# A change to a kernel

A Trainium2 kernel in raw Bass. Each change is traced through the code before it is run; then its result is given, and at the end why.

## The inputs

From the reference program:

~~~python
kernel_name = 'mk_adj_preln_d4_adj_r2_2770e9'
~~~

The reference program's inputs, by name, type and shape:

~~~text
x: float32 [16, 512, 128]
adj: float32 [512, 512]
L0_gnn_alpha_train: float32 [512]
L0_gnn_w: float32 [128, 128]
L0_gnn_d: float32 [128]
L0_gnn_fc_in_w: float32 [128, 128]
L0_gnn_fc_in_b: float32 [128]
L1_gnn_W1: float32 [128, 128]
L1_gnn_b1: float32 [128]
L1_gnn_W2: float32 [128, 128]
L1_gnn_b2: float32 [128]
L2_gnn_W1: float32 [256, 128]
L2_gnn_b1: float32 [256]
L2_gnn_g1: float32 [256]
L2_gnn_be1: float32 [256]
L2_gnn_W2: float32 [128, 256]
L2_gnn_b2: float32 [128]
L2_gnn_g2: float32 [128]
L2_gnn_be2: float32 [128]
L3_gnn_Wg0: float32 [128, 128]
L3_gnn_bg0: float32 [128]
L3_gnn_Wg1: float32 [128, 128]
L3_gnn_bg1: float32 [128]
L3_gnn_Wih: float32 [4, 512, 128]
L3_gnn_Whh: float32 [4, 512, 128]
L3_gnn_bih: float32 [4, 512]
L3_gnn_bhh: float32 [4, 512]
~~~

## The kernel

This version passes the check below. Parts that the changes do not touch are left out, as marked.

~~~python
from contextlib import ExitStack, contextmanager
import numpy as np
import concourse.bass as bass
from concourse import mybir
F32 = mybir.dt.float32
U32 = mybir.dt.uint32
ALU = mybir.AluOpType
ACT = mybir.ActivationFunctionType
AX = mybir.AxisListType
ds = bass.ds
P = 128
NB = 16
N = 512
KB = N // P
D = 128
# ... lines 16 to 88 left out
        for part, needs in enumerate(parts):
# ... lines 90 to 131 left out
        elif kind in ("y1", "y2"):
# ... lines 133 to 159 left out
class Chain:
    def __init__(self, eng, sem):
        self.eng, self.sem, self.n = eng, sem, 0
    def go(self, ins):
        ins.then_inc(self.sem, 1)
        self.n += 1
    def step(self, ins):
        self.go(ins)
        self.wait()
    def mark(self, ins):
        self.go(ins)
        return self.n
    def need(self, n):
        self.eng.wait_ge(self.sem, n)
    def wait(self):
        if self.n:
            self.eng.wait_ge(self.sem, self.n)
    def restart(self):
        self.wait()
        self.eng.sem_clear(self.sem)
        self.n = 0
# ... lines 181 to 186 left out
def build(nc, t, out):
    with ExitStack() as ctx:
# ... lines 189 to 192 left out
        X = sb("X", [P, NB, KB, D])
        H = sb("H", [P, NB, KB, D])
        C = sb("C", [P, NB * N])
        Ct = C[:, :].rearrange("p (b n) -> p b n", b=NB)
        Cn = C[:, :].rearrange("p (b k d) -> p b k d", b=NB, k=KB)
        WK = sb("WK", [P, 2 * KB, N])
        A = WK[:, 0:KB, :]
        below = WK[:, KB:2 * KB, :]
        adjT = sb("adjT", [P, KB, N])
# ... lines 202 to 212 left out
        x0T = sb("x0T", [P, 4, N])
        G = sb("G", [P, EULER, D])
        cols = sb("cols", [P, NCOLS])
        rows = sb("rows", [P, 4, D])
        sm = sb("sm", [P, 64, 4])
        stat = sb("stat", [P, 2, NB, 6])
        lnst = sb("lnst", [P, NB * KB, 6])
        lnmv = sb("lnmv", [P, NB * KB, 2])
        lnc = sb("lnc", [P, 4, NB * KB])
# ... lines 222 to 226 left out
        XYEG = sb("XYEG", [P, 2, KB, 4])
# ... lines 228 to 238 left out
        WT = [sb(f"WT{u}", [P, KB, D])[:, :, :] for u in range(2)]
        rsrow = sb("rsrow", [P, N])
        bn = sb("bn", [P, 16])
        ps = ctx.enter_context(nc.psum_tensor("ps", [P, 8, 512], F32))
        Hf = H[:, :, :, :].rearrange("p b k d -> p (b k d)")
# ... lines 244 to 263 left out
        HS, HS2, AG, HR, OO = (WK[:, 2 * k:2 * k + 2, :] for k in (0, 3, 1, 2, 3))
        RL = WK[:, 2:6, :]
# ... lines 266 to 271 left out
        ST = x0T[:, :, :].rearrange("p q n -> p (q n)")[:, 0:9 * (D + 1)].rearrange("p (k e) -> p k e", k=9)
        DTI = x0T[:, 3, N - D:N]
        w_of = WT
        def r_row(k):
            return (urow, qrow)[k // 4][0:1, (k % 4) * D:(k % 4 + 1) * D]
        S1 = [RR[:, 0, :], srow_u[:]] + [C[:, KB * N + KB * QUADS * ROW + m * N:KB * N + KB * QUADS * ROW + (m + 1) * N] for m in range(2)]
        minus = C[:, 3 * KB * N - P:3 * KB * N]
        def power(i, q):
# ... lines 280 to 292 stand in the diff
                 "m2_in", "m2_ps", "lt_ready", "tri_done", "table_in", "dc_loaded", "table_ps", "table_sb", "w_tile_ps", "w_tile_sb",
                 "x0_ready", "eu_ps", "eu_sb", "x_added",
                 "tri_zeroed", "d0_ps", "x_ready", "e_ready", "xm_ready", "row_ps", "coef_ps", "norm_ready", "root_ready",
# ... lines 296 to 312 stand in the diff
        cell_ready = [sem(f"cell_ready{s}") for s in range(2)]
        cell_tanh = [sem(f"cell_tanh{s}") for s in range(2)]
        hid_ready = [sem(f"hid_ready{s}") for s in range(2)]
# ... lines 316 to 320 left out
        def lstm_view(b0, nbt, p, nw, k):
            v = Ct[:, ds(b0, nbt), 0:nw * p]
# ... lines 323 to 327 left out
        table = lnst[:, :, :].rearrange("p a b -> p (a b)")
# ... lines 329 to 355 left out
        def big_of(f, lv, n=1):
# ... lines 357 to 379 left out
        def _(sp):
            for dst, src in ((A, t["adj"]), (adjT[:], t["adjT"]), (eye[:], t["eye"]), (below, t["below"]),
                             (cols[:], t["cols"]), (wts[:, 0:11, :], t["wts"]), (rows[:], t["rows"]),
                             (same[:], t["same"]), (seat[:], t["seat"])):
                sp.dma_start(dst, src).then_inc(S["loaded"], 16)
            for q in range(3):
                a, b = (0, 6, 11, 16)[q], (0, 6, 11, 16)[q + 1]
                sp.dma_start(X[:, a:b], t["x"][:, a:b]).then_inc(S["loaded"], 16)
            sp.wait_ge(S["ln_in"], 2)
            sp.dma_start(table[:, 0:NEED], t["dc"]).then_inc(S["dc_loaded"], 16)
            sp.wait_ge(S["l1_done"], NB)
            sp.dma_start(WihT, t["wih"]).then_inc(S["lstm_loaded"], 16)
            sp.dma_start(WhhT, t["whh"]).then_inc(S["lstm_loaded"], 16)
            for b in range(0, NB, 4):
                sp.wait_ge(S["out_ready"], b + 4)
                sp.dma_start(out[:, b:b + 4], X[:, b:b + 4]).then_inc(S["stored"], 16)
            sp.wait_ge(S["stored"], 16 * 4)
        @block.tensor
        def _(pe):
# ... lines 399 to 401 left out
            pe.wait_ge(S["loaded"], 16 * LOADS)
# ... lines 403 to 412 left out
            mm(ps[:, 4, 0:D], W["wT"], urow[:, 0:D], start=True, stop=True).then_inc(S["m2_ps"], 1)
# ... lines 414 to 455 left out
            def tile_part(t, part):
# ... lines 457 to 482 left out
                else:
                    stage = int(kind[1])
# ... lines 485 to 584 left out
            def vectors_turned(lv):
                w = width(lv)
                pe.wait_ge(S["vx_ready"] if w < P else S["v_ready"], min(lv, LOCAL - 2) + 1 if w < P else lv + 1)
# ... lines 588 to 594 left out
                m.then_inc(S["vt_ps"], 1)
            def vectors_update(lv):
                pe.wait_ge(S["vt_sb"], lv + 1)
# ... lines 598 to 612 left out
            def merge(lv):
# ... lines 614 to 621 left out
                    vectors_update(lv - 1)
                if lv < LEVELS - 1:
                    pe.wait_ge(S["fl_in"], lv + 1)
                    pe.wait_ge(S["mu_ready"], NEWTON * lv + 1)
# ... lines 626 to 631 stand in the diff
            m.then_inc(S["es_ps"], 1)
            for lv in range(LEVELS):
                merge(lv)
            vectors_turned(LEVELS - 1)
            pe.wait_ge(S["vt_sb"], LEVELS)
# ... lines 637 to 646 left out
            with pe.Fori(0, LOCAL) as l:
# ... lines 648 to 685 left out
            pe.wait_ge(S["ln_out"], NB)
            with pe.Fori(0, NB // 2) as i:
                for s in range(2):
                    pe.wait_ge(S["st1"], 2 * i + s + 1)
# ... lines 690 to 693 left out
                for s in range(2):
                    pe.wait_ge(S["agg_sb"], 2 * i + s + 1)
                    mm(ps[:, 4 * s + 1, :], W["W1"], AG[:, s, :], start=True, stop=True).then_inc(S["h1_ps"], 1)
                for s in range(2):
                    pe.wait_ge(S["h1_sb"], 2 * i + s + 1)
                    for jb in range(KB):
                        m = mm(ps[:, 4 * s + 2, jb * P:(jb + 1) * P], HR[:, s, jb * P:(jb + 1) * P], W["W2"],
# ... lines 701 to 710 left out
            pe.wait_ge(S["ln_out"], 2 * NB)
            with pe.Fori(0, NB // 2) as i:
                for s in range(2):
                    pe.wait_ge(S["st2"], 2 * i + s + 1)
                    for nb in range(KB):
                        m = mm(ps[:, 4 * s, :], HS[:, s, nb * P:(nb + 1) * P], ahT[:, nb, :],
                               start=(nb == 0), stop=(nb == KB - 1))
                    m.then_inc(S["c_agg_ps"], 1)
                for s in range(2):
                    pe.wait_ge(S["c_agg_sb"], 2 * i + s + 1)
                    for h in range(2):
                        m = mm(ps[:, 4 * s + 1 + h, :], W[("l2W1a", "l2W1b")[h]],
                               Ct[:, ds(2 * i + s, 1), :].rearrange("p o n -> p (o n)"), start=True, stop=True)
                    m.then_inc(S["c_y_ps"], 1)
                pe.wait_ge(S["c_y_seen"], 4 * i + 4)
            with pe.Fori(0, NB // 2) as i:
                for s in range(2):
                    for h in range(2):
                        m = mm(ps[:, 4 * s + h, :], W[("l2W1a", "l2W1b")[h]],
                               Ct[:, ds(2 * i + s, 1), :].rearrange("p o n -> p (o n)"), start=True, stop=True)
                    m.then_inc(S["d_y_ps"], 1)
                for s in range(2):
                    pe.wait_ge(S["d_r_sb"], 4 * i + 2 * s + 2)
                    for h in range(2):
                        m = mm(ps[:, 4 * s + 2, :], W[("l2W2a", "l2W2b")[h]], RL[:, 2 * s + h, :],
                               start=(h == 0), stop=(h == 1))
                    m.then_inc(S["d_o_ps"], 1)
                pe.wait_ge(S["d_o_sb"], 4 * i + 4)
            with pe.Fori(0, NB // 2) as i:
                for s in range(2):
                    pe.wait_ge(S["e_sb"], 2 * i + s + 1)
                    for nb in range(KB):
# ... lines 743 to 775 stand in the diff
                turns = NB // nbt // 2
                M = nbt * nw
                if p > 1:
                    for s in range(2):
                        pe.wait_ge(hid_ready[s], base)
                for i in range(turns):
                    for k in range(p):
                        n = i * p + (base + k)
                        done = i * gates_upto(p) + (gates_before(p) + gates_upto(k))
# ... lines 785 to 790 stand in the diff
                                if k == 0:
                                    m.then_inc(gate_ps[s], 1)
                            if k > 0:
# ... lines 794 to 798 left out
            with pe.Fori(0, NB // 2) as i:
                for s in range(2):
                    pe.wait_ge(S["st4"], 2 * i + s + 1)
                    for nb in range(KB):
                        m = turn(ps[:, 4 * s, nb * P:(nb + 1) * P], HS[:, s, nb * P:(nb + 1) * P])
                    m.then_inc(S["out_ps"], 1)
                pe.wait_ge(S["out_ready"], 2 * i + 2)
        @block.gpsimd
        def _(pool):
            def stage(staged, used):
                with pool.Fori(0, NB // 2) as i:
                    for s in range(2):
                        nc.gpsimd.tensor_copy(HS[:, s, :].rearrange("p (k d) -> p k d", k=KB),
                                              H[:, ds(i * 2 + s, 1), :, :].rearrange("p o k d -> p (o k) d"))\
                            .then_inc(staged, 1)
                    pool.wait_ge(used, i * 2 + 2)
            ch = Chain(pool, S["pchain"])
            go, step = ch.go, ch.step
            g_ = nc.gpsimd
            pool.wait_ge(S["loaded"], 16 * LOADS)
            g_.memset(x0T[:, :, :], 0.0).then_inc(S["table_in"], 1)
# ... lines 820 to 841 left out
            def add_into_x(t_):
                g, _, i, _ = tile_of(t_)
                pool.wait_ge(S["eu_sb"], t_ + 1)
                xb = X[:, 4 * g:4 * g + 4, i, :]
                g_.tensor_tensor(xb, xb, B1[:, :, i, :], ALU.add).then_inc(S["x_added"], 1)
# ... lines 847 to 856 left out
            def merge(lv):
# ... lines 858 to 860 left out
                if lv > 0 and w // 2 < P:
                    h, n = w // 2, P // (w // 2)
                    pool.wait_ge(S["v_ready"], lv)
                    if lv > 1:
                        pool.wait_ge(S["vt_ps"], lv - 1)
                    g_.tensor_tensor(MM[:, 2, :].rearrange("p (b n t) -> p b n t", b=KB, n=n),
                                     VVf[:, 0:KB * h].rearrange("p (b t) -> p b t", b=KB).unsqueeze(2).broadcast_to([P, KB, n, h]),
                                     same[:, lv, :].rearrange("p (n t) -> p n t", n=n).unsqueeze(1).broadcast_to([P, KB, n, h]),
                                     ALU.mult).then_inc(S["vx_ready"], 1)
# ... lines 870 to 891 left out
                for it in range(NEWTON):
                    mu, mu2 = MU[it % 2], MU[(it + 1) % 2]
                    pool.wait_ge(S["mu_ready"], NEWTON * lv + it + 1)
                    if it == 0:
                        scaled(K8[:, 0:4], cn["right"], 2e-5, ALU.mult, 1.0 - 1e-5, ALU.add)
                        scaled(K8[:, 4:8], cn["right"], 2e-5, ALU.mult, -1.0 - 1e-5, ALU.add)
                        g_.tensor_tensor(grid(LEf, lv), grid(LEf, lv), col_grid(cn["gap4"], lv), ALU.mult).then_inc(S["le_ready"], 1)
# ... lines 899 to 903 left out
                    g_.tensor_tensor(Q6[:, 3, :], Q6[:, 4, :], Q6[:, 5, :], ALU.mult).then_inc(S["pq_ready"], 1)
                    g_.tensor_tensor(PM8.rearrange("p (s c) -> p s c", s=2), mu.unsqueeze(1).broadcast_to([P, 2, KB]),
                                     signs.rearrange("p (s c) -> p s c", s=2), ALU.mult).then_inc(S["pm_ready"], 1)
                    pool.wait_ge(S["lo_ready"], NEWTON * lv + it + 1)
                    product(M8, L8, K8)
                    product(mu2, L8[:, 0:4], L8[:, 4:8], ALU.subtract)
                    g_.tensor_scalar(mu2, mu2, 0.5, None, ALU.mult).then_inc(S["br_ready"], 1)
# ... lines 911 to 915 left out
                merge(lv)
            pool.wait_ge(S["ln_out"], NB)
            pool.wait_ge(S["ut_sb"], 1)
# ... lines 919 to 926 stand in the diff
                for s in range(2):
                    nc.gpsimd.tensor_copy(HS[:, s, :], Ct[:, ds(i * 2 + s, 1), :].rearrange("p o n -> p (o n)"))\
                        .then_inc(S["st4"], 1)
                pool.wait_ge(S["out_ps"], i * 2 + 2)
        @block.scalar
        def _(act):
            fn = nc.scalar.activation
# ... lines 934 to 948 stand in the diff
            fn(sm[:, 2:4, :], sm[:, 0:2, :], ACT.Sqrt).then_inc(S["pre_sqrt_out"], 1)
            def table_fill():
                act.wait_ge(S["table_in"], 1)
                fn(ST[:, 0, 0:D], W["fc"], ACT.Copy)
                fn(DTI, ident, ACT.Copy, scale=DT)
                fn(ST[:, 0, D:D + 1], wcol["fcb"], ACT.Copy).then_inc(S["table_sb"], 1)
            def table_evict(t):
                act.wait_ge(S["table_ps"], t + 1)
                for a in range((t + 1) // 3 + 1):
                    k0, k1 = 3 * a, min(3 * a + 3, t + 2)
                    m = fn(ST[:, k0:k1, :].rearrange("p k e -> p (k e)"), ps[:, 4 + a, 0:(k1 - k0) * (D + 1)], ACT.Copy)
                m.then_inc(S["table_sb"], 1)
            def table_out():
                act.wait_ge(S["table_ps"], EULER + 1)
                fn(G[:, :, :].rearrange("p k e -> p (k e)"), ps[:, 4:6, :].rearrange("p a e -> p (a e)"), ACT.Copy)
                fn(urow[0:1, :], ps[0:1, 6, :], ACT.Copy)
                fn(qrow[0:1, :], ps[0:1, 7, :], ACT.Copy).then_inc(S["table_sb"], 1)
            table_fill()
            ln_root(0)
            def w_evict(u):
                act.wait_ge(S["w_tile_ps"], u + 1)
                fn(w_of[u % 2], ps[:, 7, :].rearrange("p (k d) -> p k d", k=KB), ACT.Copy).then_inc(S["w_tile_sb"], 1)
            def euler_input(i):
                g, q, h = i // 8, i // 2 % 4, i % 2
                if i == 0:
                    act.wait_ge(S["ln_in"], 2)
                for nb in range(2 * h, 2 * h + 2):
                    c = (4 * g + q) * KB + nb
                    m = fn(B0[:, q, nb, :], X[:, 4 * g + q, nb, :], ACT.Relu, bias=lnc[:, 3, c:c + 1],
                           scale=lnc[:, 2, c:c + 1])
                m.then_inc(S["x0_ready"], 1)
            def euler_evict(t):
                g, kind, j, _ = tile_of(t)
                act.wait_ge(S["eu_ps"], t + 1)
                if kind[0] == "s":
                    if kind == "s2" and j == 0 and g > 0:
                        act.wait_ge(S["x_added"], KB * g)
                    fn(state(kind, j), ps[:, 4 + t % BANKS, :].rearrange("p (b d) -> p b d", b=4), ACT.Copy).then_inc(S["eu_sb"], 1)
                    return
                to = {"L": LM[:, j, :], "L2": L2[:, j, :], "L3": L3[:, j, :], "x0": x0T[:, j, :], "y1": QT[:, j, :], "y2": Y2[j]}[kind]
                fn(to, ps[:, 4 + t % BANKS, :], ACT.Copy).then_inc(S["eu_sb"], 1)
            def reflect(r, j, k):
# ... lines 991 to 1007 left out
                fn(sz[:, k:KB].unsqueeze(2), SI[:, k:KB, 0, 2 * j + 1:2 * j + 2], ACT.Copy, scale=PQ[:, r % 2, 2:3])
                fn(SO[:, k:KB, 2 * j + 1:2 * j + 2], SI[:, k:KB, 0, 2 * j:2 * j + 1], ACT.Copy, scale=PQ[:, r % 2, 2:3])\
# ... lines 1010 to 1012 left out
            def keep(r):
                k, j = r // P, r % PANEL
                fn(ES[:, r - 1, :], PQ[:, r % 2, 1:4], ACT.Copy, scale=-1.0)
                fn(V[:, k:KB, r - 1:r], SI[:, k:KB, 0, 2 * j:2 * j + 1], ACT.Copy).then_inc(S["saved"], 1)
            act.wait_ge(S["tri_zeroed"], 1)
            for p in range(PANELS):
                for r in panel_rows(p):
                    reflect(r, r % PANEL, r // P)
                if p < PANELS - 1:
                    k = (p + 1) * PANEL // P
                    act.wait_ge(S["sit_ps"], p + 1)
                    fn(SIT[:, k * P:N], ps[0:NS, 2, k * P:N], ACT.Copy).then_inc(S["sit_sb"], 1)
            def vectors_turned(lv):
                n = (1, 2, 4)[max(lv - TOP + 1, 0)]
                act.wait_ge(S["vt_ps"], lv + 1)
                if lv < TOP:
                    fn(MM[:, 3, :], ps[:, 2, :], ACT.Copy).then_inc(S["vt_sb"], 1)
                elif lv == TOP:
                    fn(MM[:, 2:4, :], ps[:, 2:4, :], ACT.Copy).then_inc(S["vt_sb"], 1)
                else:
                    fn(MM[:, :, :], ps[:, 0:4, :], ACT.Copy).then_inc(S["vt_sb"], 1)
            def vectors_update(lv):
                act.wait_ge(S["qn_ps"], lv + 1)
                if lv < TOP:
                    blocks16 = flat(QT[:, :, :]).rearrange("p (b n) -> p b n", n=P)[:, 0:16:5, :]
                    fn(blocks16, ps[:, 3, :].rearrange("p (b n) -> p b n", n=P), ACT.Copy).then_inc(S["qn_sb"], 1)
                else:
                    for a in range(2):
                        m = fn(QT[:, 2 * a:2 * a + 2, a * 2 * P:(a + 1) * 2 * P], ps[:, 2 + a, :].rearrange("p (r n) -> p r n", r=2), ACT.Copy)
                    m.then_inc(S["qn_sb"], 1)
            def merge(lv):
                n = KB * seats(lv)
                if lv > 0:
                    vectors_turned(lv - 1)
                act.wait_ge(S["row_ready"], 3 * lv + 3)
                fn(zrow[:, 0:n], ps[:, 1, 0:n], ACT.Copy)
# ... lines 1049 to 1054 stand in the diff
                    act.wait_ge(S["disc_ready"], lv * (NEWTON + 1) + it + 1)
# ... lines 1056 to 1061 stand in the diff
                merge(lv)
            vectors_turned(LEVELS - 1)
            act.wait_ge(S["u_ps"], 1)
            fn(U[:, :, :], ps[:, 0:4, :], ACT.Copy).then_inc(S["z_ready"], 1)
            act.wait_ge(S["x_added"], 4 * KB)
            with act.Fori(0, LOCAL) as l:
                act.wait_ge(S["y_ps"], l + 1)
                fn(XT_[:, 0:2, :], ps[:, 5:7, :], ACT.Copy).then_inc(S["y_sb"], 1)
            for n in range(KB):
                act.wait_ge(S["vtr_ps"], n + 1)
                fn(VTs, ps[:, 7, :], ACT.Copy).then_inc(S["vtr_sb"], 1)
                act.wait_ge(S["wy_ps"], n + 1)
                fn(urow[:], ps[:, 4, :], ACT.Copy).then_inc(S["wy_sb"], 1)
                act.wait_ge(S["w_ps"], n + 1)
                fn(qrow[:], ps[:, 5, :], ACT.Copy).then_inc(S["w_sb"], 1)
            act.wait_ge(S["ut_ps"], 1)
            fn(UT[:, :, :], ps[:, 0:4, :], ACT.Copy).then_inc(S["ut_sb"], 1)
            ln(1)
            with act.Fori(0, NB // 2) as i:
                for s in range(2):
                    act.wait_ge(S["agg_ps"], i * 2 + s + 1)
                    fn(AG[:, s, :], ps[:, 4 * s, :], ACT.Copy).then_inc(S["agg_sb"], 1)
                for s in range(2):
                    act.wait_ge(S["h1_ps"], i * 2 + s + 1)
                    fn(HR[:, s, :], ps[:, 4 * s + 1, :], ACT.Relu, bias=wcol["b1"]).then_inc(S["h1_sb"], 1)
            ln(2)
            with act.Fori(0, NB // 2) as i:
                for s in range(2):
                    act.wait_ge(S["c_agg_ps"], i * 2 + s + 1)
                    fn(Ct[:, ds(i * 2 + s, 1), :].rearrange("p o n -> p (o n)"), ps[:, 4 * s, :], ACT.Copy)\
                        .then_inc(S["c_agg_sb"], 1)
            act.wait_ge(S["bn1_in"], 1)
            fn(bn[:, 4:6], bn[:, 2:4], ACT.Sqrt).then_inc(S["bn1_root"], 1)
            act.wait_ge(S["bn1_in"], 2)
            with act.Fori(0, NB // 2) as i:
                for s in range(2):
                    act.wait_ge(S["d_y_ps"], i * 2 + s + 1)
                    for h in range(2):
                        fn(RL[:, 2 * s + h, :], ps[:, 4 * s + h, :], ACT.Relu, bias=bn[:, 8 + h:9 + h],
                           scale=bn[:, 6 + h:7 + h]).then_inc(S["d_r_sb"], 1)
            act.wait_ge(S["bn2_in"], 1)
            fn(bn[:, 2:3], bn[:, 1:2], ACT.Sqrt).then_inc(S["bn2_root"], 1)
            act.wait_ge(S["bn2_in"], 2)
            with act.Fori(0, NB // 2) as i:
                for s in range(2):
# ... lines 1107 to 1127 stand in the diff
                turns, M = NB // nbt // 2, nbt * nw
                for i in range(turns):
                    for k in range(p):
                        n = i * p + (base + k)
                        done = i * gates_upto(p) + (gates_before(p) + gates_upto(k))
                        for s in range(2):
                            for j, q in enumerate(gate_order(k)):
# ... lines 1135 to 1137 left out
                                fn(gates[s][:, q, 0:M], ps[:, 4 * s + q, 0:M], ACT.Tanh if q == 2 else ACT.Sigmoid,
                                   bias=lbias[:, 4 * (p - 1) + q:4 * (p - 1) + q + 1]).then_inc(gate_sb[s], 1)
# ... lines 1140 to 1143 left out
        def _(dve):
            v = nc.vector
            ch = Chain(dve, S["dchain"])
            go, step = ch.go, ch.step
            tt, ts_, stt = v.tensor_tensor, v.tensor_scalar, v.scalar_tensor_tensor
# ... lines 1149 to 1160 stand in the diff
                inv_root(lnc[:, 2, :], lnc[:, 0, :], lnc[:, 1, :], lnc[:, 3, :])
                stt(lnc[:, 3, :], lnmv[:, :, 0], -1.0, lnc[:, 2, :], ALU.mult, ALU.mult).then_inc(S["ln_in"], 1)
            def inv_root(dst, x, root, tmp):
# ... lines 1164 to 1169 left out
            dve.wait_ge(S["loaded"], 16 * LOADS)
            go(v.tensor_reduce(sm[:, 8, :], A, AX.X, ALU.add))
            go(v.tensor_reduce(sm[:, 9, :], adjT[:, :, :], AX.X, ALU.add))
            for b in range(KB):
                go(ttr(LT[:, b, :], A[:, b, :], eye[:, b, 0:N], sm[:, 10, b:b + 1]))
            ch.wait()
# ... lines 1176 to 1193 left out
            step(tt(A, A, adjT[:, :, :], ALU.add))
# ... lines 1195 to 1197 left out
            ch.wait()
# ... lines 1199 to 1218 left out
            ts_(urow[:, 0:D], W["wT"], xcol[:, 0:1], None, ALU.mult).then_inc(S["m2_in"], 1)
# ... lines 1220 to 1223 left out
            v.tensor_copy(rsrow[:], ps[:, 0, :]).then_inc(S["lt_ready"], 1)
# ... lines 1225 to 1233 left out
            ch.wait()
# ... lines 1235 to 1242 left out
            def reflect(p, r, j, k):
                nb, c, n, last = KB - k, (KB - k) * QUAD, 2 * j, j == PANEL - 1 and p < PANELS - 1
                x, next4, mask = SI[:, k:KB, 0, 2 * j], SI[:, k:KB, :, 2 * j + 2], column(below, k, r)
                y, e, xb, yb, szv = XYEG[:, r % 2, k:KB, 1], XYEG[:, r % 2, k:KB, 2], xm[:, k:KB], ymn[:, k:KB], sz[:, k:KB]
# ... lines 1247 to 1268 left out
                if nb > 1:
# ... lines 1270 to 1272 left out
                    v.tensor_reduce(y, terms, AX.X, ALU.add).then_inc(S["y_ready"], 1)
# ... lines 1274 to 1281 left out
                else:
                    both = XYEG[:, r % 2, k, :].rearrange("p (t s) -> p s t", s=2)[:, 0, :]
                    ch.need(m_prod)
                    v.tensor_reduce(y, terms, AX.X, ALU.add).then_inc(S["y_ready"], 1)
# ... lines 1286 to 1420 left out
            def merge(lv):
# ... lines 1422 to 1521 left out
                for it in range(NEWTON):
# ... lines 1523 to 1533 left out
                    else:
# ... lines 1535 to 1540 left out
                        if it == 0:
                            dve.wait_ge(S["le_ready"], lv + 1)
                        for jb in range(KB):
                            go(ttr(TTf[:, big[jb]], TTf[:, big[jb]], LEf[:, big[jb]], fsum[:, 8 + jb:9 + jb]))
                        ch.wait()
                    dve.wait_ge(S["pq_ready"], i + 1)
# ... lines 1547 to 1549 left out
                    tt(QF[:, 1:3, :], QF[:, 1:3, :], pair(UU), ALU.subtract).then_inc(S["a_ready"], 1)
                    dve.wait_ge(S["a_ready"], i + 1)
# ... lines 1552 to 1555 left out
                    ts_(cn["disc"], cn["disc"], 1e-34, None, ALU.max).then_inc(S["disc_ready"], 1)
                    dve.wait_ge(S["pm_ready"], i + 1)
                    v.copy_predicated(L8, X8.bitcast(U32), PM8).then_inc(S["lo_ready"], 1)
                    step(stt(pair(MK), twice(a), 0.0, pair(zeros_ones), ALU.is_gt, ALU.subtract))
                    dve.wait_ge(S["sqrt_ready"], lv * (NEWTON + 1) + it + 1)
                    dve.wait_ge(S["abs_ready"], i + 1)
# ... lines 1562 to 1566 left out
                    dve.wait_ge(S["br_ready"], i + 1)
# ... lines 1568 to 1570 left out
                    if it < NEWTON - 1:
                        m.then_inc(S["mu_ready"], 1)
                        dve.wait_ge(S["mu_ready"], NEWTON * lv + it + 2)
# ... lines 1574 to 1581 left out
                if lv > 0 and width(lv - 1) < P:
                    dve.wait_ge(S["vx_ready"], lv)
                elif lv > 0:
                    dve.wait_ge(S["vt_ps"], lv)
# ... lines 1586 to 1589 left out
                else:
                    for jb in range(KB):
                        go(ttr(TTf[:, big[jb]], VVf[:, big[jb]], VVf[:, big[jb]], cn["disc"][:, jb:jb + 1]))
                    ch.wait()
                ts_(cn["disc"], cn["disc"], 1e-34, None, ALU.max).then_inc(S["disc_ready"], 1)
                dve.wait_ge(S["sqrt_ready"], (lv + 1) * (NEWTON + 1))
# ... lines 1596 to 1611 left out
                tt(own, own, gone, ALU.add).then_inc(S["v_ready"], 1)
                if lv < LEVELS - 1:
                    dve.wait_ge(S["v_ready"], lv + 1)
# ... lines 1615 to 1618 left out
                    else:
                        for c in range(2):
                            go(tt(grid(TTf[:, c * nb:(c + 1) * nb], lv), grid(VVf, lv), row_grid(ps[:, c, :], lv), ALU.mult))
                        ch.wait()
# ... lines 1623 to 1661 left out
            with dve.Fori(0, NB // 2) as i:
                for s in range(2):
                    dve.wait_ge(S["o_ps"], i * 2 + s + 1)
                    tt(blk(OO[:, s, :]), blk(ps[:, 4 * s + 2, :]), rows[:, 1, :].unsqueeze(1).broadcast_to([P, KB, D]),
                       ALU.add).then_inc(S["o_sb"], 1)
                for s in range(2):
                    dve.wait_ge(S["l1_ps"], i * 2 + s + 1)
                    xb = X[:, ds(i * 2 + s, 1), :, :].rearrange("p o k d -> p (o k d)")
                    tt(xb, xb, ps[:, 4 * s + 3, :], ALU.add).then_inc(S["l1_done"], 1)
            dve.wait_ge(S["l1_done"], NB)
            ln(2)
            with dve.Fori(0, NB // 2) as i:
                for s in range(2):
                    dve.wait_ge(S["c_y_ps"], i * 2 + s + 1)
                    for h in range(2):
                        v.bn_stats(stat[:, h, ds(i * 2 + s, 1), :].rearrange("p o n -> p (o n)"), ps[:, 4 * s + 1 + h, :])\
                            .then_inc(S["c_y_seen"], 1)
            dve.wait_ge(S["c_y_seen"], 2 * NB)
            for h in range(2):
                go(v.bn_aggr(bn[:, 10 + 2 * h:12 + 2 * h], stat[:, h].rearrange("p b n -> p (b n)")))
            ch.wait()
            mean = bn[:, 10:14].rearrange("p (h n) -> p h n", h=2)[:, :, 0]
            var = bn[:, 10:14].rearrange("p (h n) -> p h n", h=2)[:, :, 1]
            ts_(bn[:, 2:4], var, EPS, None, ALU.add).then_inc(S["bn1_in"], 1)
# ... lines 1686 to 1691 left out
            tt(bn[:, 8:10], bn[:, 8:10], wcol["l2be1"], ALU.add).then_inc(S["bn1_in"], 1)
            with dve.Fori(0, NB // 2) as i:
                for s in range(2):
                    dve.wait_ge(S["d_o_ps"], i * 2 + s + 1)
                    v.bn_stats(stat[:, 0, ds(i * 2 + s, 1), :].rearrange("p o n -> p (o n)"), ps[:, 4 * s + 2, :])\
                        .then_inc(S["d_o_sb"], 1)
                    v.tensor_copy(H[:, ds(i * 2 + s, 1), :, :].rearrange("p o k d -> p (o k d)"), ps[:, 4 * s + 2, :])\
                        .then_inc(S["d_o_sb"], 1)
            dve.wait_ge(S["d_o_sb"], 2 * NB)
            step(v.bn_aggr(bn[:, 10:12], stat[:, 0].rearrange("p b n -> p (b n)")))
            ts_(bn[:, 1:2], bn[:, 11:12], EPS, None, ALU.add).then_inc(S["bn2_in"], 1)
            dve.wait_ge(S["bn2_root"], 1)
            inv_root(bn[:, 4:5], bn[:, 1:2], bn[:, 2:3], bn[:, 3:4])
            step(tt(bn[:, 4:5], bn[:, 4:5], wcol["l2g2"], ALU.mult))
            step(tt(bn[:, 5:6], bn[:, 10:11], wcol["l2b2"], ALU.add))
# ... lines 1707 to 1719 stand in the diff
                turns, M = NB // nbt // 2, nbt * nw
                for i in range(turns):
                    for k in range(p):
                        n = i * p + (base + k)
                        done = i * gates_upto(p) + (gates_before(p) + gates_upto(k))
                        for s in range(2):
# ... lines 1726 to 1731 left out
                            else:
                                tt(tmp, gi, gg, ALU.mult).then_inc(S["cell_parts"], 1)
                                dve.wait_ge(gate_sb[s], done + 3)
                                tt(ce, gf, ce, ALU.mult).then_inc(S["cell_parts"], 1)
                                dve.wait_ge(S["cell_parts"], parts_before(p) + i * (4 * (p - 1)) + 4 * (k - 1) + 2 * s + 2)
# ... lines 1737 to 1746 left out
            with dve.Fori(0, NB // 2) as i:
                for s in range(2):
                    dve.wait_ge(S["out_ps"], i * 2 + s + 1)
                    xb = X[:, ds(i * 2 + s, 1), :, :].rearrange("p o k d -> p (o k d)")
                    tt(xb, xb, ps[:, 4 * s, :], ALU.add).then_inc(S["out_ready"], 1)
# ... lines 1752 to 1798 left out
~~~

## The check

Each version is built for the chip and then run in the instruction-level simulator with its race detector on. The run must end, and the outputs must be finite and agree with the reference within bounds. A version can fail by a data race, a semaphore race, a deadlock, NaN or inf, wrong values, a read of memory that it has not written, or a refusal by the build. The simulator fills memory that was never written with NaN and refuses most reads of bytes that still belong to an earlier tile. The race detector takes semaphore waits and drains, with what follows from them, as order. Queue order serves between TensorE's matmuls and transposes, except in the row-tile case below; on another engine it does not order a compute instruction's write after an earlier compute instruction's read, whatever the distance. It also counts as data races, when nothing orders them, two engines on one PSUM bank and 32-partition quadrant, reads included; two matmuls from different row tiles of one tiling mode into one bank and quadrant; and two Pool instructions in which different Q7 cores both read or both write the same 16 partitions, the cores being counted from each operand's start partition. A wait on an engine's compute instruction covers its earlier compute instructions. Most reads of SBUF or PSUM bytes last written under another tensor's name are refused, padding included.

## Change 1, to the kernel above

~~~diff
--- before.py
+++ after.py
@@ -280,13 +280,16 @@
             return (x0T[:, q, :], QT[:, q, :], Y2[q])[i]
         def state(kind, j):
             return S1[j].rearrange("p (b d) -> p b d", b=4) if kind == "s1" else B1[:, :, j, :]
+        minus_b0, b1_sum = (x.rearrange("p k d -> p (k d)") for x in WT)
+        b0_sum, b0_agg = x0T[:, 0, :], x0T[:, 1, :]
+        TB = HS
         wcol = {k: cols[:, o:o + n] for k, (o, n) in COLS.items()}
         W = {n: wts[:, k, :] for k, n in enumerate(
             ("fcT", "wT", "W1", "W2", "l2W1a", "l2W1b", "l2W2a", "l2W2b", "Wg0", "Wg1", "fc", "M2"))}
         ident = same[:, 0, :]
         WihT = V[:, :, :]
         WhhT = QT[:, :, :]
-        names = ("loaded", "lstm_loaded", "stored", "dchain", "achain", "pchain",
+        names = ("loaded", "lstm_loaded", "stored", "dchain", "pchain",
                  "ones_ready",
                  "pre_row", "pre_sqrt_in", "pre_sqrt_out", "pre_diag", "pre_row2",
                  "ln_in", "ln_out",
@@ -296,17 +299,17 @@
                  "dots_in", "dots_ps", "y_ready", "beta_ready", "scale_ready", "zu_ready", "g_ps", "g_ready", "pivot_ps",
                  "scaled", "saved", "so_done", "sit_ps", "sot_ps", "sit_sb", "sot_sb", "panel_ps",
                  "es_in", "es_ps", "qt_zero", "tables_ready", "rhs_ready", "row_ready", "z2_sb", "fl_in", "fl_ps", "f2_ready", "sign_in", "sign_out", "idg_ready",
-                 "mu_ready", "pq_ready", "qf_ready", "a_ready", "abs_ready", "le_ready", "pm_ready", "lo_ready", "br_ready", "disc_ready", "sqrt_ready", "v_ready", "vx_ready", "vt_ps", "vt_sb",
+                 "mu_ready", "pq_ready", "a_ready", "abs_ready", "le_ready", "pm_ready", "lo_ready", "br_ready", "disc_ready", "sqrt_ready", "v_ready", "vx_ready", "vt_ps", "vt_sb",
                  "qn_ps", "qn_sb", "u_ps", "z_ready", "gram_ps", "gram_sb", "y_ps", "y_sb", "z2_ps", "x_upd", "vtr_ps", "vtr_sb",
                  "wy_ps", "wy_sb", "w_ps", "w_sb", "back_ps", "back_done", "ut_ps", "ut_sb",
                  "agg_ps", "agg_sb", "h1_ps", "h1_sb", "o_ps", "o_sb", "l1_ps", "l1_done",
-                 "c_agg_ps", "c_agg_sb", "c_y_ps", "c_y_seen", "bn1_in", "bn1_out",
-                 "d_y_ps", "d_r_sb", "d_o_ps", "d_o_sb", "bn2_in", "bn2_out",
+                 "c_agg_ps", "c_agg_sb", "c_y_ps", "c_y_seen", "bn1_in",
+                 "d_y_ps", "d_r_sb", "d_o_ps", "d_o_sb", "bn2_in",
                  "e_sb", "e_ps", "e_done",
                  "g_agg_ps", "g_agg_sb", "g_h_ps", "g_h_sb", "g_agg2_ps", "g_agg2_sb", "g_t_ps", "g_t_sb",
                  "ln_root", "alpha_sig", "bn1_root", "bn2_root", "lstm_bias",
-                 "cell_parts",
-                 "out_ps", "out_ready", "st1", "st2", "st3", "st4")
+                 "cell_parts", "bias_ps", "bias_sb", "g_t_in",
+                 "out_ps", "out_ready", "st1", "st2", "st4")
         S = {n: sem(n) for n in names}
         gate_ps = [sem(f"gate_ps{s}") for s in range(2)]
         gate_sb = [sem(f"gate_sb{s}") for s in range(2)]
@@ -626,6 +629,21 @@
                     for c in range(2):
                         m = mm(ps[:, c, 0:n], members(lv), MMf[:, c * n:(c + 1) * n], start=True, stop=True)
                     m.then_inc(S["fl_ps"], 1)
+                if lv < 3:
+                    bias_sums(lv)
+            def bias_sums(part):
+                if part > 0:
+                    pe.wait_ge(S["bias_sb"], part)
+                if part == 0:
+                    for nb in range(KB):
+                        m = mm(ps[:, 4, nb * P:(nb + 1) * P], rsrow[0:1, nb * P:(nb + 1) * P], rows[0:1, 2, :], start=True, stop=True)
+                elif part == 1:
+                    for nb in range(KB):
+                        m = mm(ps[:, 5, :], b0_sum[:, nb * P:(nb + 1) * P], adjT[:, nb, :], start=(nb == 0), stop=(nb == KB - 1))
+                else:
+                    mm(ps[:, 6, :], W["Wg1"], b0_agg, start=True, stop=False)
+                    m = mm(ps[:, 6, :], rows[0:1, 3, :], rsrow[0:1, :], start=False, stop=True)
+                m.then_inc(S["bias_ps"], 1)
             pe.wait_ge(S["es_in"], 1)
             for l in range(LOCAL):
                 m = mm(ps[:, 3, 4 * l:4 * l + 4], seat[:, l, :], small("t2"), start=True, stop=True)
@@ -743,33 +761,29 @@
                         m = turn(ps[:, 4 * s, nb * P:(nb + 1) * P], RL[:, s, nb * P:(nb + 1) * P])
                     m.then_inc(S["e_ps"], 1)
                 pe.wait_ge(S["e_done"], 2 * i + 2)
-            pe.wait_ge(S["ln_out"], 3 * NB)
-            with pe.Fori(0, NB // 2) as i:
-                for s in range(2):
-                    pe.wait_ge(S["st3"], 2 * i + s + 1)
+            for i in range(NB // 2):
+                two = [(s, 2 * i + s) for s in range(2)]
+                for s, b in two:
+                    pe.wait_ge(S["ln_out"], 2 * NB + b + 1)
                     for nb in range(KB):
-                        m = mm(ps[:, 4 * s, :], HS[:, s, nb * P:(nb + 1) * P], adjT[:, nb, :],
-                               start=(nb == 0), stop=(nb == KB - 1))
+                        m = mm(ps[:, 4 * s, :], H[:, b, nb, :], adjT[:, nb, :], start=(nb == 0), stop=(nb == KB - 1))
                     m.then_inc(S["g_agg_ps"], 1)
-                for s in range(2):
-                    pe.wait_ge(S["g_agg_sb"], 2 * i + s + 1)
+                for s, b in two:
+                    pe.wait_ge(S["g_agg_sb"], b + 1)
                     for nb in range(KB):
                         c = slice(nb * P, (nb + 1) * P)
-                        mm(ps[:, 4 * s + 1, c], RL[:, s, c], W["Wg0"], start=True, stop=False)
-                        m = mm(ps[:, 4 * s + 1, c], rsrow[0:1, c], rows[0:1, 2, :], start=False, stop=True)
+                        m = mm(ps[:, 4 * s + 1, c], RL[:, s, c], W["Wg0"], start=True, stop=True)
                     m.then_inc(S["g_h_ps"], 1)
-                for s in range(2):
-                    pe.wait_ge(S["g_h_sb"], 2 * i + s + 1)
+                for s, b in two:
+                    pe.wait_ge(S["g_h_sb"], b + 1)
                     for nb in range(KB):
-                        m = mm(ps[:, 4 * s + 2, :], HS2[:, s, nb * P:(nb + 1) * P], adjT[:, nb, :],
-                               start=(nb == 0), stop=(nb == KB - 1))
+                        m = mm(ps[:, 4 * s + 2, :], HS2[:, s, nb * P:(nb + 1) * P], adjT[:, nb, :], start=(nb == 0), stop=(nb == KB - 1))
                     m.then_inc(S["g_agg2_ps"], 1)
-                for s in range(2):
-                    pe.wait_ge(S["g_agg2_sb"], 2 * i + s + 1)
-                    mm(ps[:, 4 * s + 3, :], W["Wg1"], RL[:, 2 + s, :], start=True, stop=False)
-                    mm(ps[:, 4 * s + 3, :], rows[0:1, 3, :], rsrow[0:1, :], start=False,
-                       stop=True).then_inc(S["g_t_ps"], 1)
-                pe.wait_ge(S["g_t_sb"], 2 * i + 2)
+                for s, b in two:
+                    pe.wait_ge(S["g_agg2_sb"], b + 1)
+                    if i > 0:
+                        pe.wait_ge(S["g_t_in"], b - 1)
+                    mm(ps[:, 4 * s + 3, :], W["Wg1"], RL[:, 2 + s, :], start=True, stop=True).then_inc(S["g_t_ps"], 1)
             pe.wait_ge(S["lstm_loaded"], 32)
             base = 0
             for p, nbt, nw in LSTM_PLAN:
@@ -785,6 +799,10 @@
                         for s in range(2):
                             if done > 0:
                                 pe.wait_ge(gate_sb[s], done)
+                            if k == 0 and p == 1:
+                                pe.wait_ge(S["g_t_sb"], 2 * i + s + 1)
+                                if i == 0:
+                                    pe.wait_ge(S["g_t_in"], NB - 1 + s)
                             for q in gate_order(k):
                                 m = mm(ps[:, 4 * s + q, 0:M], WihT[:, p - 1, q * P:(q + 1) * P],
                                        lstm_view((i * 2 + s) * nbt, nbt, p, nw, k), start=True, stop=(k == 0))
@@ -919,8 +937,6 @@
             stage(S["st1"], S["agg_ps"])
             pool.wait_ge(S["ln_out"], 2 * NB)
             stage(S["st2"], S["c_agg_ps"])
-            pool.wait_ge(S["ln_out"], 3 * NB)
-            stage(S["st3"], S["g_agg_ps"])
             for s in range(2):
                 pool.wait_ge(hid_ready[s], UNITS)
             with pool.Fori(0, NB // 2) as i:
@@ -934,15 +950,16 @@
             def ln_root(k):
                 act.wait_ge(S["ln_in"], 2 * k + 1)
                 fn(lnc[:, 1, :], lnc[:, 0, :], ACT.Sqrt).then_inc(S["ln_root"], 1)
+            def ln_relu(b):
+                for nb in range(KB):
+                    c = b * KB + nb
+                    m = fn(H[:, b, nb, :], X[:, b, nb, :], ACT.Relu, bias=lnc[:, 3, c:c + 1], scale=lnc[:, 2, c:c + 1])
+                m.then_inc(S["ln_out"], 1)
             def ln(k):
                 ln_root(k)
                 act.wait_ge(S["ln_in"], 2 * k + 2)
                 for b in range(NB):
-                    for nb in range(KB):
-                        c = b * KB + nb
-                        m = fn(H[:, b, nb, :], X[:, b, nb, :], ACT.Relu, bias=lnc[:, 3, c:c + 1],
-                               scale=lnc[:, 2, c:c + 1])
-                    m.then_inc(S["ln_out"], 1)
+                    ln_relu(b)
             act.wait_ge(S["loaded"], 16 * LOADS)
             fn(al[:], wcol["alpha"], ACT.Sigmoid).then_inc(S["alpha_sig"], 1)
             act.wait_ge(S["pre_sqrt_in"], 1)
@@ -1049,6 +1066,8 @@
                 fn(z2row[:, 0:n], ps[:, 1, 0:n], ACT.Square).then_inc(S["z2_sb"], 1)
                 if lv > 0:
                     vectors_update(lv - 1)
+                if 0 < lv < 4:
+                    bias_sums(lv - 1)
                 for it in range(NEWTON):
                     act.wait_ge(S["a_ready"], lv * NEWTON + it + 1)
                     fn(small("absa"), QF[:, 1, :], ACT.Abs).then_inc(S["abs_ready"], 1)
@@ -1056,6 +1075,11 @@
                     fn(small("root"), small("disc"), ACT.Sqrt).then_inc(S["sqrt_ready"], 1)
                 act.wait_ge(S["disc_ready"], lv * (NEWTON + 1) + NEWTON + 1)
                 fn(small("root"), small("disc"), ACT.Sqrt).then_inc(S["sqrt_ready"], 1)
+            def bias_sums(part):
+                act.wait_ge(S["bias_ps"], part + 1)
+                if part == 0:
+                    fn(minus_b0, ps[:, 4, :], ACT.Copy, scale=-1.0)
+                fn((b0_sum, b0_agg, b1_sum)[part], ps[:, 4 + part, :], ACT.Copy).then_inc(S["bias_sb"], 1)
             act.wait_ge(S["tables_ready"], 1)
             fn(roots[:, :, 4:8], roots[:, :, 0:4], ACT.Sqrt).then_inc(S["tables_ready"], 1)
             for lv in range(LEVELS):
@@ -1107,21 +1131,27 @@
                     fn(RL[:, s, :], H[:, ds(i * 2 + s, 1), :, :].rearrange("p o k d -> p (o k d)"), ACT.Identity,
                        bias=bn[:, 5:6], scale=bn[:, 4:5]).then_inc(S["e_sb"], 1)
                 act.wait_ge(S["e_ps"], i * 2 + 2)
-            ln(3)
-            with act.Fori(0, NB // 2) as i:
-                for s in range(2):
-                    act.wait_ge(S["g_agg_ps"], i * 2 + s + 1)
+            ln_root(3)
+            act.wait_ge(S["ln_in"], 8)
+            for b in range(4):
+                ln_relu(b)
+            for i in range(NB // 2):
+                two = [(s, 2 * i + s) for s in range(2)]
+                for s, b in two:
+                    act.wait_ge(S["g_agg_ps"], b + 1)
                     fn(RL[:, s, :], ps[:, 4 * s, :], ACT.Copy).then_inc(S["g_agg_sb"], 1)
-                for s in range(2):
-                    act.wait_ge(S["g_h_ps"], i * 2 + s + 1)
-                    fn(HS2[:, s, :], ps[:, 4 * s + 1, :], ACT.Relu).then_inc(S["g_h_sb"], 1)
-                for s in range(2):
-                    act.wait_ge(S["g_agg2_ps"], i * 2 + s + 1)
+                if i > 0:
+                    for s, b in two:
+                        act.wait_ge(S["g_t_in"], b - 1)
+                        fn(Ct[:, b - 2, :], TB[:, s, :], ACT.Relu).then_inc(S["g_t_sb"], 1)
+                for b in range(2 * i + 4, min(2 * i + 6, NB)):
+                    ln_relu(b)
+                for s, b in two:
+                    act.wait_ge(S["g_agg2_ps"], b + 1)
                     fn(RL[:, 2 + s, :], ps[:, 4 * s + 2, :], ACT.Copy).then_inc(S["g_agg2_sb"], 1)
-                for s in range(2):
-                    act.wait_ge(S["g_t_ps"], i * 2 + s + 1)
-                    fn(Ct[:, ds(i * 2 + s, 1), :].rearrange("p o n -> p (o n)"), ps[:, 4 * s + 3, :], ACT.Relu)\
-                        .then_inc(S["g_t_sb"], 1)
+            for s in range(2):
+                act.wait_ge(S["g_t_in"], NB - 1 + s)
+                fn(Ct[:, NB - 2 + s, :], TB[:, s, :], ACT.Relu).then_inc(S["g_t_sb"], 1)
             base = 0
             act.wait_ge(S["lstm_bias"], 1)
             for p, nbt, nw in LSTM_PLAN:
@@ -1149,12 +1179,20 @@
             def ttr(out, a, b, acc, scale=1.0, init=0.0):
                 return v.tensor_tensor_reduce(out=out, in0=a, in1=b, scale=scale, scalar=init, op0=ALU.mult,
                                               op1=ALU.add, accum_out=acc)
+            def ln_stats(b):
+                for c in range(b * KB, (b + 1) * KB):
+                    m = ch.mark(v.bn_stats(lnst[:, c, :], X[:, b, c % KB, :]))
+                return m
+            def ln_aggr(b, stats):
+                ch.need(stats)
+                for c in range(b * KB, (b + 1) * KB):
+                    go(v.bn_aggr(lnmv[:, c, :], lnst[:, c, :]))
             def ln(k):
-                for c in range(NB * KB):
-                    go(v.bn_stats(lnst[:, c, :], X[:, c // KB, c % KB, :]))
-                ch.wait()
-                for c in range(NB * KB):
-                    go(v.bn_aggr(lnmv[:, c, :], lnst[:, c, :]))
+                stats = [ln_stats(b) for b in range(NB)]
+                for b in range(NB):
+                    ln_aggr(b, stats[b])
+                ln_factors(k)
+            def ln_factors(k):
                 ch.wait()
                 ts_(lnc[:, 0, :], lnmv[:, :, 1], EPS, None, ALU.add).then_inc(S["ln_in"], 1)
                 dve.wait_ge(S["ln_root"], k + 1)
@@ -1707,13 +1745,29 @@
             step(tt(bn[:, 5:6], wcol["l2b2"], bn[:, 5:6], ALU.subtract))
             step(tt(bn[:, 5:6], bn[:, 5:6], bn[:, 4:5], ALU.mult))
             tt(bn[:, 5:6], bn[:, 5:6], wcol["l2be2"], ALU.add).then_inc(S["bn2_in"], 1)
-            with dve.Fori(0, NB // 2) as i:
-                for s in range(2):
-                    dve.wait_ge(S["e_ps"], i * 2 + s + 1)
-                    xb = X[:, ds(i * 2 + s, 1), :, :].rearrange("p o k d -> p (o k d)")
-                    tt(xb, xb, ps[:, 4 * s, :], ALU.add).then_inc(S["e_done"], 1)
-            dve.wait_ge(S["e_done"], NB)
-            ln(3)
+            ch.restart()
+            stats = []
+            for b in range(NB + 2):
+                if b < NB:
+                    dve.wait_ge(S["e_ps"], b + 1)
+                    xb = X[:, b].rearrange("p k d -> p (k d)")
+                    tt(xb, xb, ps[:, 4 * (b % 2), :], ALU.add).then_inc(S["e_done"], 1)
+                if 0 < b < NB + 1:
+                    dve.wait_ge(S["e_done"], b)
+                    stats.append(ln_stats(b - 1))
+                if b > 1:
+                    ln_aggr(b - 2, stats[b - 2])
+            ln_factors(3)
+            for i in range(NB // 2):
+                two = [(s, 2 * i + s) for s in range(2)]
+                for s, b in two:
+                    dve.wait_ge(S["g_h_ps"], b + 1)
+                    tt(HS2[:, s, :], ps[:, 4 * s + 1, :], minus_b0, ALU.max).then_inc(S["g_h_sb"], 1)
+                for s, b in two:
+                    dve.wait_ge(S["g_t_ps"], b + 1)
+                    if i > 0:
+                        dve.wait_ge(S["g_t_sb"], b - 1)
+                    tt(TB[:, s, :], ps[:, 4 * s + 3, :], b1_sum, ALU.add).then_inc(S["g_t_in"], 1)
             dve.wait_ge(S["g_t_sb"], NB)
             base = 0
             for p, nbt, nw in LSTM_PLAN:
~~~

### Trace

1. Hunks in order.
 - Names: `minus_b0, b1_sum` over WT[0], WT[1]; `b0_sum, b0_agg` over x0T[:, 0] and x0T[:, 1]; `TB = HS`. Dropped: achain, qf_ready, bn1_out, bn2_out, st3. Added: bias_ps, bias_sb, g_t_in.
 - PE: `bias_sums(lv)` ends merges 0..2, banks 4, 5, 6. The GCN loop is unrolled, reads H directly, and has no K=1 bias matmuls. LSTM p == 1 gains g_t_sb and g_t_in waits.
 - Pool: the st3 stage goes.
 - ACT: `ln_relu(b)`; bias evictions in merges 1..3; a new GCN loop with relu from TB into Ct.
 - DVE: ln is split into stats, aggr and factors; `ch.restart()`; the e loop is fused with statistics; max and add are new.

2. Algebra. Does the new form equal the old? The old h is RL·Wg0 + rs·b0, then Relu. With B = rs[n]·b0[d], relu(h'+B) = max(h', -B) + B. HS2 holds max(h', -B). Its aggregation lacks B·adjT, which is part 1: lhsT `b0_sum[:, nb*P:...]` is [node, d], rhs adjT[:, nb], output [d, n]. Part 2 gives Wg1ᵀ·b0_agg plus rows[3]⊗rsrow, so b1_sum is exactly what t lacks. Part 0 writes node on partitions and (nb, d) on columns, the layout of HS2. The values agree.

3. Accumulation bits. Part 0 has four groups in bank 4, each start and stop, in disjoint columns, none accumulated later, so a later clear harms nothing. Part 1 starts at nb=0 only. Part 2 starts bank 6, then adds the K=1 product. The Trainium skill's PSUM page says the first matmul clears the bank's bits and the rest add.

4. Bias handshake, lv = 0, 1, 2. PE part 0 issues at the end of merge 0. ACT in merge 1 runs `bias_sums(0)`, waits bias_ps 1, copies -B with no increment, then +B with bias_sb 1. PE part 1 waits bias_sb 1; ACT reaches it after `vectors_update(0)`, whose matmuls PE issues earlier in merge 1. Part 2 waits bias_sb 2 from ACT merge 2; ACT merge 3 waits bias_ps 3. No cycle: ACT's evictions stand before the Newton loop and need only the preceding PE merge.

5. Could banks 4-6 still be read by Euler evictions in merge 0? ACT's visible merge code has no euler_evict; those precede in the panel phase. PE waits mu_ready before bias part 0, and ACT's `tables_ready` increment, needed for the merge data, stands after the panels. Merge reads use banks 0-3. At the end, PE waits `vt_sb` LEVELS before using banks 5-6 for y; ACT evicted bank 6 before that.

6. Are x0T[:, 0:2] and WT free from merges to the end? Printed users are Pool's memset of x0T, ST, DTI, `power`, the Euler "x0" tile and w_evict, all before the merges. PE matmuls reading them precede bias_ps, so ACT's overwrite is covered. Lines 244 to 263 and 266 to 271 may hold other views; those lines are left out. The first DVE reads of minus_b0 and b1_sum come after its wait on `ln_root` 4, an ACT increment later than every bias eviction.

7. DVE restart. `ch.wait()` precedes `sem_clear`, so all increments have landed; only DVE waits dchain. Counts after it: b=1 stats(0) gives 4; b=2 stats(1) gives 8, aggr(0) needs 4 and goes to 12; b=3 stats(2) gives 16, aggr(1) needs 8. In-order increments make each mark sufficient. Stats b-1 wait e_done b, which is the add into X[b-1]; b=16 covers batch 15, b=17 runs aggr(15). `ln_factors` waits everything. Rewriting lnmv after ln(2)'s stt: that stt precedes DVE instructions already waited through c_y_seen and d_o_sb.

8. H without Pool. ACT rewrites H after `e_ps` 16, which PE gives after e_sb 16, so ACT's own E reads are closed. PE waits ln_out 2*NB+b+1, batch b's fourth relu. ACT makes 0..3 first, then 4,5 in trip 0, and 14,15 in trip 5; trip 6 and 7 ranges are empty. PE trip i finds its pair produced in trip i-2.

9. GCN slots, trip 1, s=0, b=2.
 - PE bank 0: ACT read batch 0, and PE waited g_agg_sb 1. Bank 1: g_h_sb 1. Bank 2: g_agg2_sb 1. Bank 3: `g_t_in` b-1 = 1, DVE's read of batch 0.
 - RL[:, 0] overwrite: g_agg_ps 3 follows PE's g_h of batch 0. RL[:, 2]: g_agg2_ps 3 follows PE's g_t of batch 0.
 - HS2[:, 0]: DVE waits g_h_ps 3, later in PE order than agg2 of batch 0.
 - TB[:, 0]: DVE waits g_t_sb 1, which is ACT's read of batch 0; ACT waited g_t_in 1 for it.
 Trip 0 needs bank 0 and 4 free of DVE's e adds: PE waited e_done 16. HS's old PE readers finished before g_t_ps.

10. Deadlock in that loop? PE g_t of trip 1 needs g_t_in 1, from DVE trip 0. ACT trip 1 waits g_agg_ps 3, then g_t_in 1 and 2, which rest on PE's trip 0 g_t and DVE only. DVE trip 1 max needs PE g_h, needing g_agg_sb, incremented before ACT's TB wait. DVE add needs g_t_sb 1, which ACT gives before g_agg2. Every arc points back. The last trip leaves 14 and 15 to the tail, giving g_t_sb 15 and 16.

11. Entry to the LSTM. With p == 1, the wait `2 * i + s + 1` fits if nbt is 1, which M ≤ 512 columns at a full-width view forces. LSTM_PLAN is not printed; `if p > 1` waiting `base` suggests p=1 first. Bank 3 waits g_t_in 15 and bank 7 waits 16, DVE's last reads; banks 0-2 and 4-6 closed by sb waits. Ct[:, b] is complete by g_t_sb. Later p wait hid_ready, and DVE waits g_t_sb 16 before cells. Where gates live is left out; ACT has waited g_t_in 16 before any gate write, so DVE's TB work is done.

12. HS at the tail: Pool's st4 copy waits hid_ready, behind DVE's g_t_sb 16 wait, so TB's reads are over. Operands: each new tensor_tensor has one PSUM input and one SBUF input of 512 fp32, and writes SBUF; legal. No st3 or other removed name is left in printed code.

13. Weighing. No printed line shows a fault. The riskiest access is ACT's write into x0T and WT during merges 1..3, closed for PE readers by `act.wait_ge(S["bias_ps"], part + 1)`; a hidden alias is the remaining doubt. In the GCN loop the TB slot is closed by `dve.wait_ge(S["g_t_sb"], b - 1)`. The forecast is a pass.

Verdict before the run: it passes the check (chance of passing: 83 in 100).

### Result

The version passed the check. It also gave the right result on a Trainium2 chip.

## Why change 1 passed

A near version failed with a data race:

~~~text
PsumBankConflict: PSUM bank conflict (core 0): DVE READ(ps) and the earlier PE WRITE(ps) both use PSUM bank 3, partitions 0-31, and nothing orders them: the earlier instruction is PE instruction #10412 and engine DVE is only synchronized with PE instructions through #10408.
Prior Instruction I-13548 :  PE Matmult out=[dt.float32@ps_set+1536:[[4096, 128], [1, 512]]] in=[dt.float32@C_set:[[8192, 128], [1, 512]], dt.float32@V_set+384:[[2048, 128], [1, 128]]] start_tensor_calc=True stop_tensor_calc=True tile_size=(128, 128) tile_position=(0, 0)  update:S[gate_ps0]++1
[cut]
~~~

From that version to this one:

~~~diff
--- before.py
+++ after.py
@@ -802,4 +802,6 @@
                             if k == 0 and p == 1:
                                 pe.wait_ge(S["g_t_sb"], 2 * i + s + 1)
+                                if i == 0:
+                                    pe.wait_ge(S["g_t_in"], NB - 1 + s)
                             for q in gate_order(k):
                                 m = mm(ps[:, 4 * s + q, 0:M], WihT[:, p - 1, q * P:(q + 1) * P],
~~~

The weak point is the hand-over of banks 3 and 7 from the GCN loop to the LSTM. DVE's `tt(TB[:, s, :], ps[:, 4 * s + 3, :], b1_sum, ALU.add)` reads them. Inside the loop PE waits `S["g_t_in"], b - 1` before reusing the slot, but after the last trip no such wait covers batches 14 and 15. The LSTM's entry wait on `g_t_sb` is only 1 for i = 0, s = 0, an early ACT increment that says nothing of DVE's read of batch 14. `gate_sb` does not help at the first cell, where `done` is 0.

The near version had only that wait. Its message shows PE #10412 writing `ps_set+1536`, which is bank 3, from C and `V_set+384`, the q = 3 gate slice, updating `gate_ps0`, with DVE's read tied to PE only through #10408. That read is likely batch 14's add, though the message does not name it. `pe.wait_ge(S["g_t_in"], NB - 1 + s)` demands 15 before bank 3 and 16 before bank 7, so both reads are done.

The deciding rule, two engines kept apart per PSUM bank and quadrant, is in the Trainium skill's PSUM page and in the message. Banks 0-2 and 4-6 need nothing more: PE already waited `g_agg_sb`, `g_h_sb` and `g_agg2_sb` up to 16.

The trace in hindsight. The forecast was right. Step 11 decided it: it names "Bank 3 waits g_t_in 15 and bank 7 waits 16, DVE's last reads", the order missing in the near version. Steps 6 and 13 left open hidden aliases of x0T and WT, on left-out lines; the pass reports none in this build. Step 11 inferred one batch per p = 1 matmul from an unprinted plan; the near message's operand `C_set:[[8192, 128], [1, 512]]` agrees. Its place for p = 1 at the start of the plan, and the location of the gates, rested on left-out lines. Step 13 called the bias writes the riskiest access; the near run shows the bank hand-over to be the one that broke.

To carry over. When a loop's PSUM reader moves to another engine and a final wait is dropped, check that the next phase's first write to each bank waits for the last trip's read by that engine, not for an early count of a different semaphore.
